# Pooling stage pushed one slot later in the software pipeline, with the waits around the masked product, fold and partition sum rearranged

A Trainium2 kernel in raw Bass, reviewed for correctness before it was run.

## The reference

~~~python
import numpy as np
import jax
import jax.numpy as jnp
def _softmax(x, axis=-1):
    return jax.nn.softmax(x, axis=axis)
def _gelu(x):
    return jax.nn.gelu(x, approximate=True)
def _silu(x):
    return jax.nn.silu(x)
def _sigmoid(x):
    return jax.nn.sigmoid(x)
def _layernorm(x, axis=-1, eps=1e-05):
    m = jnp.mean(x, axis=axis, keepdims=True)
    v = jnp.var(x, axis=axis, keepdims=True)
    return (x - m) / jnp.sqrt(v + eps)
def _scatter_add(tgt, idx, src, axis=0):
    return tgt.at[idx].add(src)
def _segment_sum(src, seg, n):
    return jax.ops.segment_sum(src, seg, n)
kernel_name = 'mk_rec_standalone_d1_rec_r8_39ba68'
def setup_inputs(seed: int=0):
    np.random.seed(seed)
    _w = jnp.asarray
    def _rec_inputs():
        import jax
        import jax.numpy as jnp
        _rk = jax.random.key(seed)
        r_user_emb = -0.000608245 + 0.100131 * jax.random.normal(jax.random.fold_in(_rk, 1), (2048, 16), jnp.float32)
        r_seq1_emb = -1.33793e-05 + 0.0999936 * jax.random.normal(jax.random.fold_in(_rk, 2), (2048, 200, 16), jnp.float32)
        r_target1_emb = -0.00064186 + 0.0999588 * jax.random.normal(jax.random.fold_in(_rk, 3), (2048, 16), jnp.float32)
        r_seq2_emb = 9.72762e-06 + 0.100021 * jax.random.normal(jax.random.fold_in(_rk, 4), (2048, 200, 16), jnp.float32)
        r_target2_emb = 0.000458123 + 0.100259 * jax.random.normal(jax.random.fold_in(_rk, 5), (2048, 16), jnp.float32)
        r_seq1_len = jax.random.randint(jax.random.fold_in(_rk, 6), (2048,), 1, 201, jnp.int32)
        r_seq2_len = jax.random.randint(jax.random.fold_in(_rk, 7), (2048,), 1, 201, jnp.int32)
        return (r_user_emb, r_seq1_emb, r_target1_emb, r_seq2_emb, r_target2_emb, r_seq1_len, r_seq2_len)
    r_user_emb, r_seq1_emb, r_target1_emb, r_seq2_emb, r_target2_emb, r_seq1_len, r_seq2_len = _rec_inputs()
    def _L0_rec_setup():
        import jax, jax.numpy as jnp
        import numpy as np
        B, L, D = (512, 200, 16)
        AH1, AH2 = (16, 8)
        MH1, MH2 = (32, 16)
        def dice(x, alpha):
            p = jax.nn.sigmoid(x)
            return p * x + (1.0 - p) * alpha * x
        def din_attention(target, seq, length, p):
            t = jnp.broadcast_to(target[:, None, :], seq.shape)
            inp = jnp.concatenate([t, seq, t - seq, t * seq], axis=-1)
            h = dice(inp @ p['aW1'] + p['ab1'], p['aal1'])
            h = dice(h @ p['aW2'] + p['ab2'], p['aal2'])
            score = (h @ p['aW3'] + p['ab3'])[..., 0]
            mask = jnp.arange(L, dtype=jnp.int32)[None, :] < length[:, None]
            score = jnp.where(mask, score, 0.0)
            return jnp.einsum('bl,bld->bd', score, seq)
        def mlp(x, p):
            h = dice(x @ p['mW1'] + p['mb1'], p['mal1'])
            h = dice(h @ p['mW2'] + p['mb2'], p['mal2'])
            return jax.nn.sigmoid(h @ p['mW3'] + p['mb3'])
        key = jax.random.key(seed)
        ks = jax.random.split(key, 24)
        s = 0.01 ** 0.5
        d = {'user_emb': jax.random.normal(ks[0], (B, D)) * s, 'seq1_emb': jax.random.normal(ks[1], (B, L, D)) * s, 'target1_emb': jax.random.normal(ks[2], (B, D)) * s, 'seq2_emb': jax.random.normal(ks[3], (B, L, D)) * s, 'target2_emb': jax.random.normal(ks[4], (B, D)) * s, 'seq1_len': jax.random.randint(ks[5], (B,), 1, L + 1, dtype=jnp.int32), 'seq2_len': jax.random.randint(ks[6], (B,), 1, L + 1, dtype=jnp.int32), 'aW1': jax.random.normal(ks[7], (4 * D, AH1)) * 0.1, 'ab1': jnp.zeros((AH1,)), 'aal1': jnp.zeros((AH1,)), 'aW2': jax.random.normal(ks[8], (AH1, AH2)) * 0.1, 'ab2': jnp.zeros((AH2,)), 'aal2': jnp.zeros((AH2,)), 'aW3': jax.random.normal(ks[9], (AH2, 1)) * 0.1, 'ab3': jnp.zeros((1,)), 'mW1': jax.random.normal(ks[10], (5 * D, MH1)) * 0.1, 'mb1': jnp.zeros((MH1,)), 'mal1': jnp.zeros((MH1,)), 'mW2': jax.random.normal(ks[11], (MH1, MH2)) * 0.1, 'mb2': jnp.zeros((MH2,)), 'mal2': jnp.zeros((MH2,)), 'mW3': jax.random.normal(ks[12], (MH2, 1)) * 0.1, 'mb3': jnp.zeros((1,))}
        return d
    _L0_rec_all = _L0_rec_setup()
    _L0_rec_in = {k: v for k, v in _L0_rec_all.items() if k in ('aW1', 'ab1', 'aal1', 'aW2', 'ab2', 'aal2', 'aW3', 'ab3', 'mW1', 'mb1', 'mal1', 'mW2', 'mb2', 'mal2', 'mW3', 'mb3')}
    del _L0_rec_all
    return {'r_user_emb': r_user_emb, 'r_seq1_emb': r_seq1_emb, 'r_target1_emb': r_target1_emb, 'r_seq2_emb': r_seq2_emb, 'r_target2_emb': r_target2_emb, 'r_seq1_len': r_seq1_len, 'r_seq2_len': r_seq2_len, 'L0_rec_aW1': _L0_rec_in['aW1'], 'L0_rec_ab1': _L0_rec_in['ab1'], 'L0_rec_aal1': _L0_rec_in['aal1'], 'L0_rec_aW2': _L0_rec_in['aW2'], 'L0_rec_ab2': _L0_rec_in['ab2'], 'L0_rec_aal2': _L0_rec_in['aal2'], 'L0_rec_aW3': _L0_rec_in['aW3'], 'L0_rec_ab3': _L0_rec_in['ab3'], 'L0_rec_mW1': _L0_rec_in['mW1'], 'L0_rec_mb1': _L0_rec_in['mb1'], 'L0_rec_mal1': _L0_rec_in['mal1'], 'L0_rec_mW2': _L0_rec_in['mW2'], 'L0_rec_mb2': _L0_rec_in['mb2'], 'L0_rec_mal2': _L0_rec_in['mal2'], 'L0_rec_mW3': _L0_rec_in['mW3'], 'L0_rec_mb3': _L0_rec_in['mb3']}
def reference(r_user_emb, r_seq1_emb, r_target1_emb, r_seq2_emb, r_target2_emb, r_seq1_len, r_seq2_len, L0_rec_aW1, L0_rec_ab1, L0_rec_aal1, L0_rec_aW2, L0_rec_ab2, L0_rec_aal2, L0_rec_aW3, L0_rec_ab3, L0_rec_mW1, L0_rec_mb1, L0_rec_mal1, L0_rec_mW2, L0_rec_mb2, L0_rec_mal2, L0_rec_mW3, L0_rec_mb3):
    import jax
    import jax.numpy as jnp
    def _L0_rec_ref(user_emb, seq1_emb, target1_emb, seq2_emb, target2_emb, seq1_len, seq2_len, aW1, ab1, aal1, aW2, ab2, aal2, aW3, ab3, mW1, mb1, mal1, mW2, mb2, mal2, mW3, mb3):
        import jax, jax.numpy as jnp
        import numpy as np
        B, L, D = (512, 200, 16)
        AH1, AH2 = (16, 8)
        MH1, MH2 = (32, 16)
        def dice(x, alpha):
            p = jax.nn.sigmoid(x)
            return p * x + (1.0 - p) * alpha * x
        def din_attention(target, seq, length, p):
            t = jnp.broadcast_to(target[:, None, :], seq.shape)
            inp = jnp.concatenate([t, seq, t - seq, t * seq], axis=-1)
            h = dice(inp @ p['aW1'] + p['ab1'], p['aal1'])
            h = dice(h @ p['aW2'] + p['ab2'], p['aal2'])
            score = (h @ p['aW3'] + p['ab3'])[..., 0]
            mask = jnp.arange(L, dtype=jnp.int32)[None, :] < length[:, None]
            score = jnp.where(mask, score, 0.0)
            return jnp.einsum('bl,bld->bd', score, seq)
        def mlp(x, p):
            h = dice(x @ p['mW1'] + p['mb1'], p['mal1'])
            h = dice(h @ p['mW2'] + p['mb2'], p['mal2'])
            return jax.nn.sigmoid(h @ p['mW3'] + p['mb3'])
        p = dict(aW1=aW1, ab1=ab1, aal1=aal1, aW2=aW2, ab2=ab2, aal2=aal2, aW3=aW3, ab3=ab3, mW1=mW1, mb1=mb1, mal1=mal1, mW2=mW2, mb2=mb2, mal2=mal2, mW3=mW3, mb3=mb3)
        pool1 = din_attention(target1_emb, seq1_emb, seq1_len, p)
        pool2 = din_attention(target2_emb, seq2_emb, seq2_len, p)
        emb = jnp.concatenate([user_emb, pool1, target1_emb, pool2, target2_emb], axis=1)
        return mlp(emb, p)
    y = _L0_rec_ref(r_user_emb, r_seq1_emb, r_target1_emb, r_seq2_emb, r_target2_emb, r_seq1_len, r_seq2_len, L0_rec_aW1, L0_rec_ab1, L0_rec_aal1, L0_rec_aW2, L0_rec_ab2, L0_rec_aal2, L0_rec_aW3, L0_rec_ab3, L0_rec_mW1, L0_rec_mb1, L0_rec_mal1, L0_rec_mW2, L0_rec_mb2, L0_rec_mal2, L0_rec_mW3, L0_rec_mb3)
    return y
_drawn_inputs = setup_inputs
def setup_inputs(seed=0):
    import zlib
    import numpy as np
    out = dict(_drawn_inputs(seed))
    spreads = {'L0_rec_ab1': (0.0, 0.8),
     'L0_rec_aal1': (0.0, 0.8),
     'L0_rec_ab2': (0.0, 0.8),
     'L0_rec_aal2': (0.0, 0.8),
     'L0_rec_mb1': (0.0, 0.8),
     'L0_rec_mal1': (0.0, 0.8),
     'L0_rec_mb2': (0.0, 0.8),
     'L0_rec_mal2': (0.0, 0.8)}
    factors = {'r_user_emb': 8.0,
     'r_seq1_emb': 8.0,
     'r_target1_emb': 8.0,
     'r_seq2_emb': 8.0,
     'r_target2_emb': 8.0,
     'L0_rec_aW1': 8.0,
     'L0_rec_aW2': 8.0,
     'L0_rec_aW3': 8.0,
     'L0_rec_mW1': 8.0,
     'L0_rec_mW2': 8.0,
     'L0_rec_mW3': 8.0}
    for name, (base, spread) in spreads.items():
        noise = np.random.default_rng([zlib.crc32(name.encode()), seed]).standard_normal(out[name].shape)
        drawn = base * np.exp(spread * noise) if base else spread * noise
        out[name] = jnp.asarray(drawn.astype(out[name].dtype))
    for name, factor in factors.items():
        out[name] = (out[name] * factor).astype(out[name].dtype)
    return out
~~~

## The kernel before

This version passed the check below.

~~~python
from contextlib import ExitStack
import numpy as np
import concourse.bass as bass
from concourse import mybir
F32 = mybir.dt.float32
BF16 = mybir.dt.bfloat16
I32 = mybir.dt.int32
U16 = mybir.dt.uint16
ALU = mybir.AluOpType
ACT = mybir.ActivationFunctionType
AX_X = mybir.AxisListType.X
P = 128
B, L, D = 2048, 200, 16
AH1, AH2 = 16, 8
MH1, MH2 = 32, 16
TU = 64
NT = 2 * B // TU
NU, NI = 8, 4
NK = L // NI
KH = NK // 2
KC = 5
UC = NK * NI
COLS = NU * UC
HC = COLS // 2
BC = 2 * UC
SC = NU * KC * NI
RING = 6
PARTS = 3
CK = PARTS * NU
FC = (KH + 1) * D // 2
C_G8 = 0
C_POOL = C_G8 + 8
C_TOK = C_POOL + 32
C_Q4 = C_TOK + NK
C_JT = C_Q4 + 4
C_W3 = C_JT + 4
C_END = C_W3 + KC * P
K_R1, K_R8, K_R16, K_R32, K_SEL = 0, P, 2 * P, 3 * P, 4 * P
K_ONE8 = K_SEL + 4 * P
K_W32 = K_ONE8 + P
K_W16A = K_W32 + MH2 + 2
K_W8 = K_W16A + 2
K_W16B = K_W8 + 3
K_MW1 = K_W16B + 4 * AH1 + AH2 + 2
K_B1 = K_MW1 + MH1
K_B3 = K_B1 + AH1
K_END = K_B3 + 2
R_MW2, R_MB1 = 0, MH2
R_AL = R_MB1 + 1
R_B2, R_W3 = R_AL + 4, R_AL + 5
R_W1 = R_W3 + 1
R_W2 = R_W1 + 4 * AH1
R_W3M, R_MB2 = R_W2 + AH2, R_W2 + AH2 + 1
R_M1 = R_MB2 + 1
R_B3, R_MB3 = R_M1 + 4 * MH1, R_M1 + 4 * MH1 + 1
R_END = R_MB3 + 1
A_M1, A_1, A_M2, A_2 = range(4)
def shape_constants():
    p = np.arange(P)
    big = np.zeros((P, C_END), np.float32)
    big[:, C_G8:C_G8 + 8] = p[:, None] // 16 == np.arange(8)
    big[:, C_POOL:C_POOL + 32] = p[:, None] // 4 == np.arange(32)
    big[:, C_TOK:C_TOK + NK] = NK * (p[:, None] % 4) + np.arange(NK)
    big[:, C_Q4:C_Q4 + 4] = p[:, None] // 32 == np.arange(4)
    big[:, C_JT:C_JT + 4] = 2 * (p[:, None] // 64) + (p[:, None] // 16) % 2 == np.arange(4)
    w3 = np.zeros((P, KC, P), np.float32)
    for r in range(P):
        half, q, j = r // 64, (r // 16) % 4, (r // 8) % 2
        for kk in range(KC):
            w3[r, kk, 32 * q + 2 * (KC * half + kk) + j] = 1
    big[:, C_W3:] = w3.reshape(P, -1)
    rep = np.zeros((5 * D, K_W32), np.float32)
    rep[:8, K_ONE8:] = 1
    for at, width in ((K_R1, 1), (K_R8, 8), (K_R16, 16), (K_R32, 32)):
        rep[:width, at:at + P] = np.arange(width)[:, None] == p % width
    for p_ in range(P):
        kh, f = (p_ // 32) % 2, p_ % 16
        rep[(2 * D if kh else 0) + f, K_SEL + p_] = 1
        if kh == 0:
            rep[4 * D + f, K_SEL + P + p_] = 1
        rep[D + f, K_SEL + 2 * P + p_] = 1
        rep[3 * D + f, K_SEL + 3 * P + p_] = 1
    hot = np.zeros((CK, 4, BC), np.float32)
    for k in range(CK):
        u = k % NU
        hot[k, u // 2, (u % 2) * UC:(u % 2 + 1) * UC] = 1
    hot_bits = hot.reshape(CK, -1).astype(np.uint16) * np.uint16(0x3F80)
    return big, rep, hot_bits
def build(nc, seqs, targets, lens, heads, params, cbig, chot, y_out):
    bias_dram = nc.dram_tensor("bias_parts", (NT, CK * P), BF16).ap()
    with ExitStack() as ctx:
        def sb(name, shape, dt=F32):
            return ctx.enter_context(nc.sbuf_tensor(name, shape, dt))
        def psum(name, shape):
            return ctx.enter_context(nc.psum_tensor(name, shape, F32))
        def sem(name):
            return ctx.enter_context(nc.semaphore(name))
        big = sb("big", [P, C_END])
        par = sb("par", [5 * D, K_END])
        hot = sb("hot", [CK, 4 * BC], BF16)
        ones = sb("ones", [1, NT])
        R = sb("R", [P, R_END])
        beta = sb("beta", [P, 4])
        is_one = sb("is_one", [P, 4])
        ratio = sb("ratio", [P, 4])
        inv_beta = sb("inv_beta", [P, 4])
        oma = sb("oma", [P, 4])
        w3beta = sb("w3beta", [P, 1])
        w2beta = sb("w2beta", [P, AH2])
        w3ab = sb("w3ab", [8, 2])
        Ws = sb("Ws", [P, AH1])
        Wc = sb("Wc", [P, AH1])
        BDc = sb("BDc", [P, P])
        BD2 = sb("BD2", [P, 64])
        W3s = sb("W3s", [P, KC * P])
        M1 = sb("M1", [P, 4, P])
        M2 = sb("M2", [P, 64])
        M3 = sb("M3", [64, 4])
        tnat = sb("tnat", [P, 512])
        tT = sb("tT", [P, NT * NU])
        lens_i = sb("lens_i", [P, P], I32)
        LN = sb("LN", [P, P])
        Cres = sb("Cres", [NT, NU * P])
        C3 = sb("C3", [NT, PARTS, NU * P], BF16)
        Z = sb("Z", [P, 2, 512])
        ZT = sb("ZT", [P, 2, 512])
        pooled = sb("pooled", [P, NT * D])
        pooledT = sb("pooledT", [P, NT * D])
        X = sb("X", [P, RING, 2 * NK * D])
        cb = sb("cb", [CK, RING, P], BF16)
        XT = sb("XT", [P, 2, COLS])
        W1t = sb("W1t", [P, 2, P])
        W1c = sb("W1c", [P, 2, P])
        W1 = sb("W1", [P, 2, NU, P])
        G1 = sb("G1", [P, 2, 2, BC])
        H1 = sb("H1", [P, 2, COLS])
        G2 = sb("G2", [P, 2, 2, BC])
        H2 = sb("H2", [P, 2, HC])
        SCb = sb("SCb", [P, 2, SC])
        SR = sb("SR", [P, 2, SC])
        MK = sb("MK", [P, 2, 2 * NK], I32)
        SM = sb("SM", [P, 2, 2 * NK])
        PR = sb("PR", [P, 2, 2 * NK * D])
        PF = sb("PF", [P, 2, 2, (KH + 1) * D])
        g1 = sb("g1", [P, 512])
        h1 = sb("h1", [P, 512])
        g2 = sb("g2", [64, 512])
        h2 = sb("h2", [64, 512])
        yt = sb("yt", [4, 512])
        x1 = psum("x1", [P, 4, 512])
        x2 = psum("x2", [P, 2, 512])
        sc = psum("sc", [P, 512])
        pp = psum("pp", [P, 512])
        params_in, targets_in, heads_in, big_in, hot_in, lens_in = (
            sem(n) for n in ("params_in", "targets_in", "heads_in", "big_in", "hot_in", "lens_in"))
        x_in = [sem(f"x_in{r}") for r in range(RING)]
        cb_in = [sem(f"cb_in{r}") for r in range(RING)]
        zeroed, rep_done, rep_ready, par_ready = sem("zeroed"), sem("rep_done"), sem("rep_ready"), sem("par_ready")
        dve_chain = sem("dve_chain")
        tT_ready, bdc_ready, c_done, c_split, c_stored = sem("tT_ready"), sem("bdc_ready"), sem("c_done"), sem("c_split"), sem("c_stored")
        w23_ready, m_ready = sem("w23_ready"), sem("m_ready")
        xt_ready, w_ready, l1_done, silu1_ready, h1_ready = sem("xt_ready"), sem("w_ready"), sem("l1_done"), sem("silu1_ready"), sem("h1_ready")
        l2_done, silu2_ready, h2_ready = sem("l2_done"), sem("silu2_ready"), sem("h2_ready")
        l3_done, s_evac, st_done, ws_ready, mk_done, sm_ready = sem("l3_done"), sem("s_evac"), sem("st_done"), sem("ws_ready"), sem("mk_done"), sem("sm_ready")
        prod_ready, sum_done, pooled_done = sem("prod_ready"), sem("sum_done"), sem("pooled_done")
        w_mul, w_add = sem("w_mul"), sem("w_add")
        fold_ready, w3ab_ready = sem("fold_ready"), sem("w3ab_ready")
        zt_ready, pt_ready, head_mm, head_sig, head_gate, head_h, y_ready, y_stored = (
            sem(n) for n in ("zt_ready", "pt_ready", "head_mm", "head_sig", "head_gate", "head_h", "y_ready", "y_stored"))
        tok = big[:, C_TOK:C_TOK + NK]
        FIRST, LAST = -2, NT + 4
        LOOP0 = 5
        LOOPS = (NT - 1 - LOOP0) // RING
        LOOP1 = LOOP0 + LOOPS * RING
        def run_slots(eng, step):
            for s in range(FIRST, LOOP0):
                step(s, s)
            with eng.Fori(0, LOOPS) as n:
                for d in range(RING):
                    step(n * RING + (LOOP0 + d), LOOP0 + d, n)
            for s in range(LOOP1, LAST):
                step(s, s)
        def tile(slot, known, rnd, lag):
            return rnd is not None or 0 <= known - lag < NT, slot - lag, known - lag
        def tiles_before(t, known, rnd, n):
            return rnd is not None or known >= n
        def loads(known, rnd):
            done = 16 * (known // RING + 1)
            return done if rnd is None else rnd * 16 + done
        block = ctx.enter_context(nc.Block())
        @block.sync
        def _(sp):
            def load_x(t, r):
                sp.dma_start(X[:, r, :].rearrange("p (j c) -> p j c", j=2),
                             seqs[bass.ds(t, 1), :, :, :].rearrange("o j p c -> p (o j) c")).then_inc(x_in[r], 16)
            def load_bias(t, r):
                sp.dma_start(cb[:, r, :], bias_dram[bass.ds(t, 1), :].rearrange("o (k m) -> (o k) m", m=P)
                             ).then_inc(cb_in[r], 16)
            sp.dma_start(tnat[:], targets).then_inc(targets_in, 16)
            for t in range(RING):
                load_x(t, t)
            sp.wait_ge(c_split, PARTS)
            sp.dma_start(bias_dram[:, :], C3[:].rearrange("t a m -> t (a m)")).then_inc(c_stored, 16)
            sp.wait_ge(c_stored, 16)
            for t in range(RING):
                load_bias(t, t)
            sp.dma_start(Z[:].rearrange("p n c -> p (n c)"), heads).then_inc(heads_in, 16)
            def load(t, r):
                sp.wait_ge(prod_ready, t - (RING - 1))
                load_x(t, r)
                load_bias(t, r)
            rounds = (NT - RING) // RING
            with sp.Fori(0, rounds) as n:
                for r in range(RING):
                    load(n * RING + (RING + r), r)
            for t in range(RING * (rounds + 1), NT):
                load(t, t % RING)
            sp.wait_ge(y_ready, 1)
            sp.dma_start(y_out, yt[:]).then_inc(y_stored, 16)
            sp.wait_ge(y_stored, 16)
        @block.scalar
        def _(act):
            act.dma_start(par[:], params).then_inc(params_in, 16)
            act.dma_start(big[:], cbig).then_inc(big_in, 16)
            act.dma_start(hot[:].bitcast(U16), chot).then_inc(hot_in, 16)
            act.dma_start(lens_i[:], lens).then_inc(lens_in, 16)
            act.wait_ge(big_in, 16)
            act.wait_ge(rep_ready, 1)
            def step(slot, known, rnd=None):
                runs, t, k = tile(slot, known, rnd, 3)
                if runs:
                    act.wait_ge(l3_done, t + 1)
                    if tiles_before(t, k, rnd, 2):
                        act.wait_ge(st_done, t - 1)
                    nc.scalar.activation(SCb[:, k % 2, :].rearrange("p (k u i) -> p k u i", u=NU, i=NI),
                                         sc[:, 0:SC].rearrange("p (u k i) -> p k u i", u=NU, i=NI),
                                         ACT.Identity, bias=R[:, R_B3:R_B3 + 1]).then_inc(s_evac, 1)
                runs, t, k = tile(slot, known, rnd, 0)
                for a in range(2):
                    runs, t, k = tile(slot, known, rnd, 0)
                    if runs:
                        act.wait_ge(l1_done, 2 * t + (a + 1))
                        nc.scalar.activation(G1[:, a], x1[:, 2 * a:2 * a + 2, 0:BC], ACT.Silu).then_inc(silu1_ready, 1)
                    runs, t, k = tile(slot, known, rnd, -1)
                    if runs:
                        if a == 0:
                            act.wait_ge(w_add, t + 1)
                            if tiles_before(t, k, rnd, 2):
                                act.wait_ge(l1_done, 2 * t - 2)
                        for g in range(4 * a, 4 * a + 4):
                            nc.scalar.activation(
                                W1[:, k % 2, :, g * AH1:(g + 1) * AH1],
                                W1c[:, k % 2, :].rearrange("p (u h) -> p u h", u=NU),
                                ACT.Identity, scale=big[:, C_G8 + g:C_G8 + g + 1]).then_inc(w_ready, 1)
                runs, t, k = tile(slot, known, rnd, 1)
                if runs:
                    act.wait_ge(l2_done, t + 1)
                    if tiles_before(t, k, rnd, 2):
                        act.wait_ge(h2_ready, t - 1)
                    nc.scalar.activation(G2[:, k % 2], x2[:, :, 0:BC], ACT.Silu,
                                         bias=R[:, R_B2:R_B2 + 1]).then_inc(silu2_ready, 1)
            run_slots(act, step)
            act.wait_ge(head_mm, 1)
            nc.scalar.activation(g1[:], x1[:, 0, :], ACT.Sigmoid, bias=R[:, R_MB1:R_MB1 + 1]).then_inc(head_sig, 1)
            act.wait_ge(head_mm, 2)
            nc.scalar.activation(g2[:], x1[0:64, 1, :], ACT.Sigmoid, bias=R[0:64, R_MB2:R_MB2 + 1]).then_inc(head_sig, 1)
            act.wait_ge(head_mm, 3)
            nc.scalar.activation(yt[:], x1[0:4, 2, :], ACT.Sigmoid, bias=R[0:4, R_MB3:R_MB3 + 1]).then_inc(y_ready, 1)
        @block.vector
        def _(dve):
            count = [0]
            def chain(ins):
                count[0] += 1
                ins.then_inc(dve_chain, 1)
                dve.wait_ge(dve_chain, count[0])
            nc.vector.memset(ones[:], 1.0).then_inc(zeroed, 1)
            nc.vector.memset(PF[:], 0.0).then_inc(zeroed, 1)
            dve.wait_ge(targets_in, 16)
            nc.vector.transpose(tT[:], tnat[:]).then_inc(tT_ready, 1)
            w8 = par[0:8, K_W8:K_W8 + 3]
            dve.wait_ge(params_in, 16)
            chain(nc.vector.tensor_tensor(w3ab[:, 0:1], w8[:, 2:3], w8[:, 0:1], ALU.mult))
            nc.vector.tensor_tensor(w3ab[:, 1:2], w3ab[:, 0:1], w8[:, 1:2], ALU.mult).then_inc(w3ab_ready, 1)
            dve.wait_ge(rep_done, 1)
            nc.vector.tensor_copy(R[:], x2[:, 0, 0:R_END]).then_inc(rep_ready, 1)
            dve.wait_ge(rep_ready, 1)
            dve.wait_ge(big_in, 16)
            w1m = [R[:, R_W1 + m * AH1:R_W1 + (m + 1) * AH1] for m in range(4)]
            nc.vector.tensor_tensor(Ws[:], w1m[1], w1m[2], ALU.subtract).then_inc(ws_ready, 1)
            chain(nc.vector.tensor_tensor(Wc[:], w1m[0], w1m[2], ALU.add))
            nc.vector.tensor_tensor(BDc[:].rearrange("p (g h) -> p g h", g=8),
                                    big[:, C_G8:C_G8 + 8].unsqueeze(2).to_broadcast([P, 8, AH1]),
                                    Wc[:].unsqueeze(1).to_broadcast([P, 8, AH1]), ALU.mult).then_inc(bdc_ready, 1)
            alphas = R[:, R_AL:R_AL + 4]
            chain(nc.vector.tensor_scalar(oma[:], alphas, -1.0, 1.0, ALU.mult, ALU.add))
            chain(nc.vector.tensor_scalar(is_one[:], oma[:], 0.0, 2.0 ** -30, ALU.is_equal, ALU.mult))
            chain(nc.vector.tensor_tensor(beta[:], oma[:], is_one[:], ALU.add))
            chain(nc.vector.reciprocal(inv_beta[:], beta[:]))
            chain(nc.vector.tensor_tensor(ratio[:], alphas, inv_beta[:], ALU.mult))
            chain(nc.vector.tensor_scalar(w2beta[:], R[:, R_W2:R_W2 + AH2], beta[:, A_1:A_1 + 1], None, ALU.mult))
            nc.vector.tensor_tensor(BD2[:].rearrange("p (g h) -> p g h", g=8),
                                    big[:, C_G8:C_G8 + 8].unsqueeze(2).to_broadcast([P, 8, AH2]),
                                    w2beta[:].unsqueeze(1).to_broadcast([P, 8, AH2]),
                                    ALU.mult).then_inc(par_ready, 1)
            dve.wait_ge(c_done, 1)
            c_ps = x1[0:NT, 0:2, :].rearrange("p b c -> p (b c)")
            nc.vector.tensor_copy(C3[:, 0, :], c_ps).then_inc(c_split, 1)
            dve.wait_ge(c_split, 1)
            chain(nc.vector.tensor_tensor(Cres[:], c_ps, C3[:, 0, :], ALU.subtract))
            nc.vector.tensor_copy(C3[:, 1, :], Cres[:]).then_inc(c_split, 1)
            dve.wait_ge(c_split, 2)
            chain(nc.vector.tensor_tensor(Cres[:], Cres[:], C3[:, 1, :], ALU.subtract))
            nc.vector.tensor_copy(C3[:, 2, :], Cres[:]).then_inc(c_split, 1)
            dve.wait_ge(lens_in, 16)
            chain(nc.vector.tensor_copy(LN[:], lens_i[:]))
            chain(nc.vector.tensor_scalar(w3beta[:], R[:, R_W3:R_W3 + 1], beta[:, A_2:A_2 + 1], None, ALU.mult))
            nc.vector.tensor_scalar(W3s[:], big[:, C_W3:C_END], w3beta[:, 0:1], None,
                                    ALU.mult).then_inc(par_ready, 1)
            def step(slot, known, rnd=None):
                runs, t, k = tile(slot, known, rnd, -1)
                if runs:
                    dve.wait_ge(x_in[k % RING], loads(k, rnd))
                    if tiles_before(t, k, rnd, 2):
                        dve.wait_ge(l1_done, 2 * t - 2)
                    nc.vector.transpose(
                        XT[:, k % 2, :].rearrange("p (u k i) -> p k u i", u=NU, i=NI),
                        X[:, k % RING, :].rearrange("p (j k f) -> p k j f", j=2, f=D)).then_inc(xt_ready, 1)
                runs, t, k = tile(slot, known, rnd, 3)
                if runs:
                    dve.wait_ge(s_evac, t + 1)
                    if tiles_before(t, k, rnd, 2):
                        dve.wait_ge(sm_ready, t - 1)
                    nc.vector.transpose(SR[:, k % 2, :], SCb[:, k % 2, :]).then_inc(st_done, 1)
                    for j in range(2):
                        nc.vector.tensor_scalar(MK[:, k % 2, j * NK:(j + 1) * NK], tok, LN[:, bass.ds(t * 2 + j, 1)],
                                                -1.0, ALU.is_lt, ALU.mult).then_inc(mk_done, 1)
                    dve.wait_ge(st_done, t + 1)
                    dve.wait_ge(mk_done, 2 * t + 2)
                    nc.vector.tensor_tensor(
                        SM[:, k % 2, :].bitcast(I32).rearrange("p (j m k) -> p j m k", j=2, k=KC),
                        MK[:, k % 2, :].rearrange("p (j m k) -> p j m k", j=2, k=KC),
                        SR[:, k % 2, :].bitcast(I32).rearrange("p (k m j) -> p j m k", k=KC, j=2)[:, :, 0:2 * KC, :],
                        ALU.bitwise_and).then_inc(sm_ready, 1)
                runs, t, k = tile(slot, known, rnd, 4)
                if runs:
                    dve.wait_ge(sum_done, t + 1)
                    nc.vector.reduce_sum(pooled[:, bass.ds(t * D, D)],
                                         pp[:, 0:FC].rearrange("p (k f) -> p f k", f=D),
                                         AX_X).then_inc(pooled_done, 1)
                runs, t, k = tile(slot, known, rnd, 0)
                if runs:
                    for a in range(2):
                        dve.wait_ge(silu1_ready, 2 * t + (a + 1))
                        if a == 0 and tiles_before(t, k, rnd, 2):
                            dve.wait_ge(l2_done, t - 1)
                        nc.vector.scalar_tensor_tensor(
                            out=H1[:, k % 2, a * HC:(a + 1) * HC].rearrange("p (b c) -> p b c", b=2),
                            in0=x1[:, 2 * a:2 * a + 2, 0:BC], scalar=ratio[:, A_1:A_1 + 1], in1=G1[:, a],
                            op0=ALU.mult, op1=ALU.add).then_inc(h1_ready, 1)
                runs, t, k = tile(slot, known, rnd, 1)
                if runs:
                    dve.wait_ge(silu2_ready, t + 1)
                    if tiles_before(t, k, rnd, 2):
                        dve.wait_ge(l3_done, t - 1)
                    nc.vector.scalar_tensor_tensor(
                        out=H2[:, k % 2, :].rearrange("p (b c) -> p b c", b=2), in0=x2[:, :, 0:BC],
                        scalar=ratio[:, A_2:A_2 + 1], in1=G2[:, k % 2], op0=ALU.mult, op1=ALU.add).then_inc(h2_ready, 1)
            run_slots(dve, step)
            dve.wait_ge(heads_in, 16)
            for n in range(2):
                nc.vector.transpose(ZT[:, n, :], Z[:, n, :]).then_inc(zt_ready, 1)
            dve.wait_ge(pooled_done, NT)
            nc.vector.transpose(pooledT[:], pooled[:]).then_inc(pt_ready, 1)
            dve.wait_ge(head_sig, 1)
            chain(nc.vector.tensor_scalar(g1[:], g1[:], oma[:, A_M1:A_M1 + 1], R[:, R_AL + A_M1:R_AL + A_M1 + 1], ALU.mult, ALU.add))
            nc.vector.scalar_tensor_tensor(out=h1[:], in0=x1[:, 0, :], scalar=R[:, R_MB1:R_MB1 + 1], in1=g1[:],
                                           op0=ALU.add, op1=ALU.mult).then_inc(head_h, 1)
            dve.wait_ge(head_sig, 2)
            chain(nc.vector.tensor_scalar(g2[:], g2[:], oma[0:64, A_M2:A_M2 + 1], R[0:64, R_AL + A_M2:R_AL + A_M2 + 1],
                                          ALU.mult, ALU.add))
            nc.vector.scalar_tensor_tensor(out=h2[:], in0=x1[0:64, 1, :], scalar=R[0:64, R_MB2:R_MB2 + 1],
                                           in1=g2[:], op0=ALU.add, op1=ALU.mult).then_inc(head_h, 1)
        @block.gpsimd
        def _(pool):
            pool.wait_ge(rep_ready, 1)
            pool.wait_ge(tT_ready, 1)
            pool.wait_ge(ws_ready, 1)
            pool.wait_ge(zeroed, 2)
            def step(slot, known, rnd=None):
                runs, t, k = tile(slot, known, rnd, -2)
                if runs:
                    if tiles_before(t, k, rnd, 2):
                        pool.wait_ge(w_ready, 8 * t - 8)
                    nc.gpsimd.tensor_tensor(
                        W1t[:, k % 2, :].rearrange("p (u h) -> p u h", u=NU),
                        R[:, R_W1 + 3 * AH1:R_W1 + 4 * AH1].unsqueeze(1).to_broadcast([P, NU, AH1]),
                        tT[:, bass.ds(t * NU, NU)].unsqueeze(2).to_broadcast([P, NU, AH1]),
                        ALU.mult).then_inc(w_mul, 1)
                    pool.wait_ge(w_mul, t + 1)
                    nc.gpsimd.tensor_tensor(
                        W1c[:, k % 2, :].rearrange("p (u h) -> p u h", u=NU),
                        W1t[:, k % 2, :].rearrange("p (u h) -> p u h", u=NU),
                        Ws[:].unsqueeze(1).to_broadcast([P, NU, AH1]), ALU.add).then_inc(w_add, 1)
                if known == 0 and rnd is None:
                    for n in range(4):
                        nc.gpsimd.tensor_tensor(
                            M1[:, n, :].rearrange("p (c h) -> p c h", c=4),
                            R[:, R_M1 + n * MH1:R_M1 + (n + 1) * MH1].unsqueeze(1).to_broadcast([P, 4, MH1]),
                            big[:, C_JT:C_JT + 4].unsqueeze(2).to_broadcast([P, 4, MH1]), ALU.mult).then_inc(m_ready, 1)
                    nc.gpsimd.tensor_tensor(
                        M2[:].rearrange("p (c h) -> p c h", c=4),
                        R[:, R_MW2:R_MW2 + MH2].unsqueeze(1).to_broadcast([P, 4, MH2]),
                        big[:, C_Q4:C_Q4 + 4].unsqueeze(2).to_broadcast([P, 4, MH2]), ALU.mult).then_inc(m_ready, 1)
                    nc.gpsimd.tensor_scalar(M3[:], big[0:64, C_G8:C_G8 + 4], R[0:64, R_W3M:R_W3M + 1], None,
                                            ALU.mult).then_inc(m_ready, 1)
                runs, t, k = tile(slot, known, rnd, 3)
                if runs:
                    pool.wait_ge(sm_ready, t + 1)
                    if tiles_before(t, k, rnd, 2):
                        pool.wait_ge(sum_done, t - 1)
                    nc.gpsimd.tensor_tensor(
                        PR[:, k % 2, :].rearrange("p (c f) -> p c f", f=D), X[:, k % RING, :].rearrange("p (c f) -> p c f", f=D),
                        SM[:, k % 2, :].unsqueeze(2).to_broadcast([P, 2 * NK, D]), ALU.mult).then_inc(prod_ready, 1)
                    pool.wait_ge(prod_ready, t + 1)
                    halves = PR[:, k % 2, :].rearrange("p (j h c) -> p h j c", j=2, h=2)
                    nc.gpsimd.tensor_tensor(PF[:, k % 2, :, 0:KH * D], halves[:, 0], halves[:, 1],
                                            ALU.add).then_inc(fold_ready, 1)
            run_slots(pool, step)
        @block.tensor
        def _(pe):
            pe.wait_ge(params_in, 16)
            mm = nc.tensor.matmul
            for at, lo, hi, rows, which in ((0, K_W32, K_W16A, 32, K_R32), (R_AL + 1, K_W16A, K_W8, 16, K_R16),
                                            (R_AL + 3, K_W8, K_W16B, 8, K_R8), (R_W1, K_W16B, K_MW1, 16, K_R16)):
                mm(x2[:, 0, at:at + hi - lo], par[0:rows, which:which + P], par[0:rows, lo:hi], start=True, stop=True)
            for n in range(4):
                mm(x2[:, 0, R_M1 + n * MH1:R_M1 + (n + 1) * MH1], par[:, K_SEL + n * P:K_SEL + (n + 1) * P],
                   par[:, K_MW1:K_MW1 + MH1], start=True, stop=True)
            mm(x2[:, 0, R_B3:R_B3 + 2], par[0:1, K_R1:K_R1 + P], par[0:1, K_B3:K_B3 + 2], start=True, stop=False)
            pe.wait_ge(w3ab_ready, 1)
            mm(x2[:, 0, R_B3:R_B3 + 1], par[0:8, K_ONE8:K_ONE8 + P], w3ab[:, 1:2], start=False,
               stop=True).then_inc(rep_done, 1)
            pe.wait_ge(zeroed, 1)
            pe.wait_ge(bdc_ready, 1)
            pe.wait_ge(tT_ready, 1)
            for bank in range(2):
                mm(x1[0:NT, bank, :].rearrange("p (s h) -> p s h", h=AH1), ones[:],
                   par[0:1, K_B1:K_B1 + AH1].unsqueeze(1).to_broadcast([1, 32, AH1]), start=True, stop=False)
                for u in range(4 * bank, 4 * bank + 4):
                    last = mm(x1[0:NT, bank, (u % 4) * P:(u % 4 + 1) * P],
                              tT[:].rearrange("p (t u) -> p u t", u=NU)[:, u, :], BDc[:], start=False, stop=u % 4 == 3)
            last.then_inc(c_done, 1)
            pe.wait_ge(par_ready, 2)
            pe.wait_ge(hot_in, 16)
            pe.wait_ge(c_split, PARTS)
            def step(slot, known, rnd=None):
                runs, t, k = tile(slot, known, rnd, 0)
                if runs:
                    for a in range(2):
                        if a == 0:
                            pe.wait_ge(cb_in[k % RING], loads(k, rnd))
                            pe.wait_ge(xt_ready, t + 1)
                            pe.wait_ge(w_ready, 8 * t + 8)
                        if tiles_before(t, k, rnd, 1):
                            pe.wait_ge(h1_ready, 2 * t + (a - 1))
                        for bank in (2 * a, 2 * a + 1):
                            mm(x1[:, bank, 0:BC], cb[:, k % RING, :], hot[:, bank * BC:(bank + 1) * BC],
                               start=True, stop=False)
                            for u in (2 * bank, 2 * bank + 1):
                                last = mm(x1[:, bank, (u % 2) * UC:(u % 2 + 1) * UC], W1[:, k % 2, u, :],
                                          XT[:, k % 2, u * UC:(u + 1) * UC], start=False, stop=u % 2 == 1)
                        last.then_inc(l1_done, 1)
                runs, t, k = tile(slot, known, rnd, 1)
                if runs:
                    pe.wait_ge(h1_ready, 2 * t + 2)
                    if tiles_before(t, k, rnd, 1):
                        pe.wait_ge(h2_ready, t)
                    hv = H1[:, k % 2, :].rearrange("p (u c) -> p u c", u=NU)
                    for v in range(2):
                        for half in range(2):
                            last = mm(x2[64 * half:64 * half + 64, v, 0:BC].rearrange("p (u c) -> p u c", u=4), BD2[:],
                                      hv[:, 4 * v:4 * v + 4, half * KH * NI:(half + 1) * KH * NI], start=True, stop=True)
                    last.then_inc(l2_done, 1)
                runs, t, k = tile(slot, known, rnd, 2)
                if runs:
                    pe.wait_ge(h2_ready, t + 1)
                    if tiles_before(t, k, rnd, 1):
                        pe.wait_ge(s_evac, t)
                    hv = H2[:, k % 2, :].rearrange("p (u k c) -> p k u c", u=NU, k=KC)
                    for kk in range(KC):
                        last = mm(sc[:, 0:SC].rearrange("p (u c) -> p u c", u=NU), W3s[:, kk * P:(kk + 1) * P],
                                  hv[:, kk], start=kk == 0, stop=kk == KC - 1)
                    last.then_inc(l3_done, 1)
                runs, t, k = tile(slot, known, rnd, 3)
                if runs:
                    pe.wait_ge(fold_ready, t + 1)
                    if tiles_before(t, k, rnd, 1):
                        pe.wait_ge(pooled_done, t)
                    for c in range(4):
                        last = mm(pp[32 * c:32 * c + 32, 0:FC], big[:, C_POOL:C_POOL + 32],
                                  PF[:, k % 2, c // 2, (c % 2) * FC:(c % 2 + 1) * FC], start=True, stop=True)
                    last.then_inc(sum_done, 1)
            run_slots(pe, step)
            pe.wait_ge(m_ready, 6)
            pe.wait_ge(zt_ready, 2)
            for n in range(2):
                mm(x1[:, 0, :], M1[:, n, :], ZT[:, n, :], start=n == 0, stop=False)
            pe.wait_ge(pt_ready, 1)
            for n in range(2):
                last = mm(x1[:, 0, :], M1[:, 2 + n, :], pooledT[:, n * 512:(n + 1) * 512], start=False, stop=n == 1)
            last.then_inc(head_mm, 1)
            pe.wait_ge(head_h, 1)
            mm(x1[0:64, 1, :], M2[:], h1[:], start=True, stop=True).then_inc(head_mm, 1)
            pe.wait_ge(head_h, 2)
            mm(x1[0:4, 2, :], M3[:], h2[:], start=True, stop=True).then_inc(head_mm, 1)
def kernel(**inputs):
    import concourse.bacc as bacc
    from concourse.bass_utils import run_bass_kernel_spmd
    a = {k.removeprefix("L0_rec_"): np.asarray(v) for k, v in inputs.items()}
    big, rep, hot = shape_constants()
    params = np.zeros((5 * D, K_END), np.float32)
    params[:, :K_W32] = rep
    w1 = a["aW1"].reshape(4, D, AH1)
    def put(at, *columns):
        for c in columns:
            c = c.reshape(len(c), -1)
            params[:len(c), at:at + c.shape[1]] = c
            at += c.shape[1]
    put(K_W32, a["mW2"], a["mb1"], a["mal1"])
    put(K_W16A, a["aal1"], a["mal2"])
    put(K_W8, a["aal2"], a["ab2"], a["aW3"])
    put(K_W16B, *w1, a["aW2"], a["mW3"], a["mb2"])
    put(K_MW1, a["mW1"])
    put(K_B1, a["ab1"][None])
    put(K_B3, a["ab3"], a["mb3"])
    targets = np.concatenate([a["r_target1_emb"], a["r_target2_emb"]])
    lens = np.concatenate([a["r_seq1_len"], a["r_seq2_len"]])
    heads = np.zeros((2, 2, 32, 2, NT // 2, D), np.float32)
    of_tile = [v.reshape(NT // 2, 2, 32, D).transpose(1, 2, 0, 3)
               for v in (a["r_user_emb"], a["r_target1_emb"], a["r_target2_emb"])]
    heads[:, 0, :, 0], heads[:, 1, :, 0], heads[:, 0, :, 1] = of_tile
    arrays = {
        "seqs": np.concatenate([a["r_seq1_emb"], a["r_seq2_emb"]]).reshape(NT, 2, P, NK * D),
        "targets": targets.reshape(NT // 4, 4, 2, 4, NU, D).transpose(3, 1, 4, 0, 2, 5).reshape(P, 512),
        "lens": np.repeat(lens.reshape(NT * 2, 32).T, NI, axis=0),
        "heads": heads.reshape(P, 2 * 512),
        "params": params, "cbig": big, "chot": hot,
    }
    arrays = {k: np.ascontiguousarray(v) for k, v in arrays.items()}
    nc = bacc.Bacc("TRN2", target_bir_lowering=False, num_devices=1)
    args = [nc.dram_tensor(f"in_{k}", v.shape, mybir.dt.from_np(v.dtype), kind="ExternalInput").ap()
            for k, v in arrays.items()]
    y = nc.dram_tensor("y", (4, 512), F32, kind="ExternalOutput").ap()
    build(nc, *args, y)
    r = run_bass_kernel_spmd(nc, [{f"in_{k}": v for k, v in arrays.items()}], core_ids=[0])
    return r.results[0]["y"].reshape(2, 2, NT // 4, 32).transpose(2, 1, 0, 3).reshape(B, 1)
~~~

## The change

The partition-sum matmul used to run in the same slot as the GpSimd product and fold that feed it, so TensorE and then VectorE stalled on GpSimd. The change moves the sum to lag 4 and the reduction into `pooled` to lag 5, and adds one slot at the end to drain the pipeline. GpSimd now waits for the old sum only before it overwrites `PF`, and its product waits only for the fold that last read `PR`. VectorE gets an explicit wait on `prod_ready` before it writes a mask buffer again.

~~~diff
--- before.py
+++ after.py
@@ -167,9 +167,9 @@
         fold_ready, w3ab_ready = sem("fold_ready"), sem("w3ab_ready")
         zt_ready, pt_ready, head_mm, head_sig, head_gate, head_h, y_ready, y_stored = (
             sem(n) for n in ("zt_ready", "pt_ready", "head_mm", "head_sig", "head_gate", "head_h", "y_ready", "y_stored"))
         tok = big[:, C_TOK:C_TOK + NK]
-        FIRST, LAST = -2, NT + 4
+        FIRST, LAST = -2, NT + 5
         LOOP0 = 5
         LOOPS = (NT - 1 - LOOP0) // RING
         LOOP1 = LOOP0 + LOOPS * RING
         def run_slots(eng, step):
@@ -335,14 +335,16 @@
                         nc.vector.tensor_scalar(MK[:, k % 2, j * NK:(j + 1) * NK], tok, LN[:, bass.ds(t * 2 + j, 1)],
                                                 -1.0, ALU.is_lt, ALU.mult).then_inc(mk_done, 1)
                     dve.wait_ge(st_done, t + 1)
                     dve.wait_ge(mk_done, 2 * t + 2)
+                    if tiles_before(t, k, rnd, 2):
+                        dve.wait_ge(prod_ready, t - 1)
                     nc.vector.tensor_tensor(
                         SM[:, k % 2, :].bitcast(I32).rearrange("p (j m k) -> p j m k", j=2, k=KC),
                         MK[:, k % 2, :].rearrange("p (j m k) -> p j m k", j=2, k=KC),
                         SR[:, k % 2, :].bitcast(I32).rearrange("p (k m j) -> p j m k", k=KC, j=2)[:, :, 0:2 * KC, :],
                         ALU.bitwise_and).then_inc(sm_ready, 1)
-                runs, t, k = tile(slot, known, rnd, 4)
+                runs, t, k = tile(slot, known, rnd, 5)
                 if runs:
                     dve.wait_ge(sum_done, t + 1)
                     nc.vector.reduce_sum(pooled[:, bass.ds(t * D, D)],
                                          pp[:, 0:FC].rearrange("p (k f) -> p f k", f=D),
@@ -416,13 +418,15 @@
                 runs, t, k = tile(slot, known, rnd, 3)
                 if runs:
                     pool.wait_ge(sm_ready, t + 1)
                     if tiles_before(t, k, rnd, 2):
-                        pool.wait_ge(sum_done, t - 1)
+                        pool.wait_ge(fold_ready, t - 1)
                     nc.gpsimd.tensor_tensor(
                         PR[:, k % 2, :].rearrange("p (c f) -> p c f", f=D), X[:, k % RING, :].rearrange("p (c f) -> p c f", f=D),
                         SM[:, k % 2, :].unsqueeze(2).to_broadcast([P, 2 * NK, D]), ALU.mult).then_inc(prod_ready, 1)
                     pool.wait_ge(prod_ready, t + 1)
+                    if tiles_before(t, k, rnd, 2):
+                        pool.wait_ge(sum_done, t - 1)
                     halves = PR[:, k % 2, :].rearrange("p (j h c) -> p h j c", j=2, h=2)
                     nc.gpsimd.tensor_tensor(PF[:, k % 2, :, 0:KH * D], halves[:, 0], halves[:, 1],
                                             ALU.add).then_inc(fold_ready, 1)
             run_slots(pool, step)
@@ -490,9 +494,9 @@
                     for kk in range(KC):
                         last = mm(sc[:, 0:SC].rearrange("p (u c) -> p u c", u=NU), W3s[:, kk * P:(kk + 1) * P],
                                   hv[:, kk], start=kk == 0, stop=kk == KC - 1)
                     last.then_inc(l3_done, 1)
-                runs, t, k = tile(slot, known, rnd, 3)
+                runs, t, k = tile(slot, known, rnd, 4)
                 if runs:
                     pe.wait_ge(fold_ready, t + 1)
                     if tiles_before(t, k, rnd, 1):
                         pe.wait_ge(pooled_done, t)
~~~

## The check

The check is the build for the chip, then a run in the instruction-level simulator with its race detector on. The run must end, and the outputs must be finite and agree with the reference within bounds. The ways it can end:

A. it passes
B. a data race: two accesses to the same memory (SBUF, PSUM or DRAM) that nothing orders, a PSUM bank conflict among them
C. a semaphore race: a wait that different increments can meet, or an increment or clear that is not ordered with a wait and can change what the wait sees
D. deadlock or hang: instructions wait on each other for ever, whether the build finds the cycle, the simulator stops, or the run times out
E. NaN or inf turns up in an output or on the way
F. wrong values: finite, but they differ from the reference by more than the check allows
G. a read of memory that was never written or still holds another tile's data, or an access out of bounds
H. the build refuses the kernel: no space, an operand or instruction that the hardware rules do not allow, or a check of the builder such as low-precision accumulation
I. the chip stops the program with an error

## The review, before the run

**Trip ranges.** `NT` = 64, `LOOP0` = 5, `LOOPS` = 58 // 6 = 9 and `LOOP1` = 59, so the loop covers slots 5 to 58. Inside the loop `tile` returns true without a test, so every lag must be valid there.
- The new largest lag is 5. At slot 5 it gives t = 0, and at slot 58 it gives t = 53.
- The prologue ends at slot 4, where lag 5 gives -1 and is skipped.
- The epilogue runs to slot 68, because `LAST` = 69. Lag 5 then covers t = 54 to 63, and lag 4 ends with t = 63 at slot 67.
- `tiles_before` is always true in the loop. The smallest t there is 1 at lag 4 (needs 1) and 2 at lag 3 (needs 2).
- `RING` is even, so `k % 2` matches the real parity.

**SM (least trusted place).** VectorE writes `SM[:, k % 2]` and GpSimd's product reads it.
- The old lag-4 reduction in slot s-1 waited for the sum of tile s-5. That implied the product of tile s-5 had finished before slot s wrote `SM` for tile s-3.
- With lag 5 the reduction of s-5 comes after that write, so the implied order is gone.
- The new `dve.wait_ge(prod_ready, t - 1)` replaces it. A count of t-1 means products 0 to t-2 are done, which is exactly the last reader of this half.

**PR.** The product of t overwrites what the fold of t-2 read. `pool.wait_ge(fold_ready, t - 1)` means folds 0 to t-2 are done. The Trainium skill's "GPSIMD Engine Reference" says consecutive Pool instructions are no barrier, so an explicit wait is right. `prod_ready >= t + 1` still orders the product before the fold.

**PF.** The fold of t overwrites the half that the sum of t-2 read. `pool.wait_ge(sum_done, t - 1)` now stands directly before the fold. TensorE reads after `fold_ready >= t + 1`. The zero padding in columns 400 to 415 comes from the memset and is never overwritten.

**pp bank.** TensorE writes tile t after `pooled_done >= t`, and VectorE reads after `sum_done >= t + 1`. The two strictly alternate, so no PSUM collision can occur.

**Other implied orders.** No other VectorE write leaned on the old reduction.
- `XT` waits on `l1_done`, `H1` on `l2_done` and `H2` on `l3_done`.
- `SR` and `MK` are guarded by `sm_ready >= t - 1`.
- `pooled` columns are disjoint.
- `SCb` (`st_done`), `W1c` (`w_ready`), `G1` (through `h1_ready` and `l1_done`) and `G2` (`h2_ready`) keep their guards.
- `X` and `cb` reloads wait on `prod_ready >= t - 5`, which is the product of the tile six back. It covers the transpose and layer-1 reads through the chain to `sm_ready`.

**Deadlock, slot s.**
- TensorE's sum of s-4 needs the fold of s-4 (GpSimd slot s-1) and the reduction of s-5 (VectorE slot s).
- That reduction needs the sum of s-5 (TensorE slot s-1). It stands before H1 of slot s, so it does not wait for this slot's layer 1.
- The `SM` write of s-3 needs the product of s-5 (GpSimd slot s-2) and the evacuation of s-3, which ACT does first in slot s after layer 3 in TensorE slot s-1.
- GpSimd's fold of s-3 needs the sum of s-5 (TensorE slot s-1).
- Every edge goes to an earlier slot or forward within a slot, so no cycle forms.
- At the end, sum 63 runs in slot 67 and reduction 63 in slot 68, so `pooled_done >= NT` is met.

**Semaphores.** `prod_ready`, `fold_ready`, `sum_done` and `pooled_done` each have one incrementing engine and rise by one per tile to 64. They are not cleared in this code. A third waiter on `prod_ready` is harmless.

**Build and numerics.** Shapes, dtypes and arithmetic are unchanged. The `pooled` slice in the loop ends at 53·16 + 16 = 864 of 1024 columns. Three consecutive waits before one instruction are no more than TensorE's layer 1 already has.

Chances: A 92%, B 3%, C 1%, D 1.5%, E 0.3%, F 1%, G 0.5%, H 0.5%, I 0.2%.

Forecast: A

## The result

The version passed the check.

## An earlier try

An earlier version of this change failed with a data race:

~~~text
RaceCondition: Single-core race (core 0)
WRITE(SM) without proper synchronization with prior op READ(SM) which is Pool instruction #256, but this WRITE is only synchronized with Pool instructions through #255.
Prior Instruction I-1382 :  PL TensorTensor wait:S[fold_ready]>=57 out=[dt.float32@PR_set:[[3200, 128], [1, 1600]]] in=[dt.float32@X_set+6400:[[9600, 128], [1, 1600]], dt.float32@SM_set:[[200, 128], [1, 100], [0, 16]]] op=AluOpType.mult  update:S[prod_ready]++1
Current Instruction I-1106 : DVE TensorTensor wait:S[mk_done]>=122 out=[dt.int32@SM_set:[[200, 128], [1, 100]]] in=[dt.int32@MK_set:[[200, 128], [1, 100]], dt.int32@SR_set:[[320, 128], [1, 2], [2, 10], [32, 5]]] op=AluOpType.bitwise_and  update:S[sm_ready]++1
~~~

From that version to this one:

~~~diff
--- before.py
+++ after.py
@@ -336,6 +336,8 @@
                                                 -1.0, ALU.is_lt, ALU.mult).then_inc(mk_done, 1)
                     dve.wait_ge(st_done, t + 1)
                     dve.wait_ge(mk_done, 2 * t + 2)
+                    if tiles_before(t, k, rnd, 2):
+                        dve.wait_ge(prod_ready, t - 1)
                     nc.vector.tensor_tensor(
                         SM[:, k % 2, :].bitcast(I32).rearrange("p (j m k) -> p j m k", j=2, k=KC),
                         MK[:, k % 2, :].rearrange("p (j m k) -> p j m k", j=2, k=KC),
~~~

## Which parts matter

Each of these was run through the same check:

- the change without its part at lines 339 to 339 (from `nc.vector.tensor_tensor(`) of the kernel before: failed with a data race ("RaceCondition: Single-core race (core 0) / WRITE(SM) without proper synchronization with prior op READ(SM) which is Pool instruction #256, but this WRITE is only synchronized with Pool instructions through #255. / Prior Instruction I-1382 :  PL TensorTensor wait:S[fold_ready]>=57 out=[dt.float32@PR_set:[[3200, 128], [1, 1600]]] in=[dt.float32@X_set+6400:[[9600, 128], [1, 1600]], dt.float32@SM_set:[[200, 128], [1, 100], [0, 16]]] op=AluOpType.mult  update:S[prod_ready]++1")
- the change without its part at lines 420 to 420 (from `pool.wait_ge(sum_done, t - 1)`) of the kernel before: passed the check
- the change without its part at lines 425 to 425 (from `halves = PR[:, k % 2, :].rearrange("p (j h c) -> p h j c", j=2, h=2)`) of the kernel before: failed with a data race ("RaceCondition: Single-core race (core 0) / WRITE(PF) without proper synchronization with prior op READ(PF) which is PE instruction #112, but this WRITE is only synchronized with PE instructions through #111. / Prior Instruction I-1573 :  PE Matmult wait:S[fold_ready]>=1 out=[dt.float32@pp_set:[[512, 32], [1, 208]]] in=[dt.float32@PF_set:[[1664, 128], [1, 208]], dt.float32@big_set+8:[[738, 128], [1, 32]]] start_tensor_calc=True stop_tensor_calc=True tile_size=(128, 32) tile_position=(0, 0) ")

## Why

The move leaves the arithmetic alone. What it changes is which waits happen to order the reuse of `SM`, `PR` and `PF`.

**SM.** In slot s VectorE writes `SM` for tile s-3, and GpSimd's product of tile s-5 is the last reader of that half. Before the change, the reduction at lag 4 in slot s-1 waited for the sum of s-5, which follows the fold and product of s-5. At lag 5 that reduction stands after the write. The new line `dve.wait_ge(prod_ready, t - 1)` names the reader directly: products 0 to t-2 are done.

The earlier try, without this line, failed. So did the run with this part left out, with the same report. In that report the writer waits `S[mk_done]>=122`, and 2t + 2 = 122 gives t = 60. The reader waits `S[fold_ready]>=57`, and t - 1 = 57 gives t = 58. They are two tiles apart and use the same half.

The code explains why tile 60 is the first. In slot s VectorE first transposes `X` of tile s+1, after `x_in`. SyncE reloads that tile only after `sp.wait_ge(prod_ready, t - (RING - 1))`, which for tile s+1 means products 0 to s-5. So the `X` reload orders the `SM` write by accident while there is a next tile:
- Slot 62 transposes tile 63 and covers the `SM` write of tile 59.
- Slot 63 has no tile 64, so the `SM` write of tile 60 is bare. Tiles 61 to 63 are bare in the same way.

The explicit wait is therefore needed for the last four tiles and redundant before them.

**PF.** The fold of t overwrites what the sum of t-2 read. With `pool.wait_ge(sum_done, t - 1)` before the fold left out, the check reported a race on `PF`. The reader waits `S[fold_ready]>=1`, so it belongs to the sum of tile 0, and the next fold into that half is tile 2's.

TensorE's matmuls counted in the code agree. There are 20 before the slots. Slots 0 to 4 then hold 60 of layer 1, 16 of layer 2 and 15 of layer 3, which makes 111. Number 112 is the first matmul of the sum of tile 0. The fold of tile 2 is ordered after layer 3 of tile 2, through `s_evac`, `sm_ready` and `prod_ready`. In slot 4 that layer stands just before the sum of tile 0.

**PR.** `pool.wait_ge(fold_ready, t - 1)` makes the product wait for the fold that read its half. Keeping the old `sum_done` wait at this place also passed. That wait is stronger, because a sum follows its fold, so the new one only lets the product start sooner. Having no wait there at all was not run.

**pp.** TensorE waits for `pooled_done >= t`, and VectorE waits for `sum_done >= t + 1`. They alternate on the one bank whatever the lag.

**End of the pipeline.** `LAST = NT + 5` makes slot 68 the last, where lag 5 gives tile 63. With the old `LAST`, `pooled_done` would stop at 63 and `dve.wait_ge(pooled_done, NT)` would never be met (not run).

The evidence does not settle whether the kernel became faster. Nor does it test each lag alone: no run leaves out only the shift of the sum, only the shift of the reduction or only the extra slot.

## On a chip

No run on a chip and no timing is shown, so the expected gain from removing the stall stays open. The silicon accuracy of the Silu and Sigmoid tables is open too: "ScalarE: Activation LUTs" in the Trainium skill says that each table is generated to an error budget per function and is not exact in fp32.

## The review in hindsight

The review forecast A and was right. The step that decided it was to look for orders that the old lag-4 reduction had supplied without saying so, and to match each against a line: "That implied the product of tile s-5 had finished before slot s wrote `SM` for tile s-3." It named `SM` as the least trusted place, and the earlier try failed exactly there. It also placed the `PF` wait correctly, as the left-out run confirms.

One step is incomplete: "so the implied order is gone." The order through the reduction is gone throughout, but only tiles 60 to 63 are left with none. For earlier tiles the `X` reload still orders the write, because VectorE's transpose of tile s+1 waits on `x_in` and SyncE had waited on `prod_ready`. The review quotes that reload wait itself, under `X` and `cb`, but does not connect it with `SM`. The conclusion is unaffected. The connection would have shown that a version without the new wait is sound through the whole loop and breaks only in the drain, where a trace of the steady state finds nothing.

The passing run agrees that the `fold_ready` wait before the product is enough, though no run shows that a wait is needed there: the page cited warns of partitions that a different core wrote, and here the product and the fold work on the same partitions. The left-out run adds that the older, stronger wait also passed.

## What to carry to other kernels

When a stage is moved to a later slot, list every buffer whose reuse was ordered through that stage's wait for any tile, and check that each is still ordered after its last reader on every engine that reads it. Trace the drain slots separately from the steady state: here the input reload ordered `SM` until there was no next tile to load, and the race appeared at tile 60 of 64. When a wait is moved from one instruction to a later one, check which buffer each instruction overwrites. `PF` needed the `sum_done` wait before the fold, while before the product a weaker wait was enough.
